# A change to a kernel

A Trainium2 kernel in raw Bass. Each change is traced through the code before it is run; then its result is given, and at the end why.

## The inputs

From the reference program:

~~~python
kernel_name = 'mk_perceiver_d1_seqx_r8_4dff60'
~~~

The reference program's inputs, by name, type and shape:

~~~text
x: float32 [64, 64, 128]
ctx_1024: float32 [64, 128, 128]
L0_xattn_Wq: float32 [128, 128]
L0_xattn_bq: float32 [128]
L0_xattn_Wk: float32 [128, 128]
L0_xattn_bk: float32 [128]
L0_xattn_Wv: float32 [128, 128]
L0_xattn_bv: float32 [128]
L0_xattn_Wo: float32 [128, 128]
L0_xattn_bo: float32 [128]
L0_xattn_gamma: float32 [128]
L0_xattn_beta: float32 [128]
L0_attn_Wq: float32 [128, 128]
L0_attn_bq: float32 [128]
L0_attn_Wk: float32 [128, 128]
L0_attn_bk: float32 [128]
L0_attn_Wv: float32 [128, 128]
L0_attn_bv: float32 [128]
L0_attn_Wo: float32 [128, 128]
L0_attn_bo: float32 [128]
L0_ffn_shared_w1: float32 [512, 128]
L0_ffn_shared_w2: float32 [128, 512]
L0_ffn_experts_w1: float32 [8, 512, 128]
L0_ffn_experts_w2: float32 [8, 128, 512]
L0_ffn_gate_w: float32 [8, 128]
~~~

## The kernel

This version passes the check below. Parts that the changes do not touch are left out, as marked.

~~~python
import numpy as np
import concourse.bass as bass
from concourse import mybir
from contextlib import ExitStack
F32 = mybir.dt.float32
F16 = mybir.dt.float16
BF16 = mybir.dt.bfloat16
U32 = mybir.dt.uint32
I32 = mybir.dt.int32
ALU = mybir.AluOpType
ACT = mybir.ActivationFunctionType
AX = mybir.AxisListType
B, S, SK, D = 64, 64, 128, 128
HEADS = 16
HD = D // HEADS
P = 128
EPS = 1e-5
E, HID = 8, 512
XSCALE = float(HD) ** -0.5
ASCALE = float(D) ** -0.5
MASKED = -1e30
CONSTS = 57
NT = B * S // P
HALVES = 16
PAIRS = 2
CB = 4
GROUPS = 4
JH = 4
UNITS = PAIRS * GROUPS
VW = 2 * HD + 1
NE = E + 1
CH = HID // P
RING = 4
GT = 4
FG = NT // GT
BEFORE = 6
BT = 2
BR = BT * P
U_N = GT * P
BU = CH // 2
T = B * S
REGION = T + BR
ROW = D + 2
BLOCKS = -(-((2 * T + E * (BR - 1)) // BR) // 8) * 8
LB = 8
N0 = BEFORE * CH
N1 = N0 + BLOCKS * BU
NU = N1 + (FG - BEFORE) * CH
NOWHERE = 1 << 20
ROWS = ["xbq", "xbk", "xbv", "xbo", "abq", "abk", "abv", "abo", "gamma", "beta"]
MATS = ["xWq", "xWk", "xWv", "xWo", "aWq", "aWk", "aWv", "aWo"]
MISC = [("xnT", 0, 1, 0), ("lg", 0, 0, 0), ("qk", 0, -2, 1),
# ... lines 53 to 57 left out
        ("x2T", 6, -3, 1), ("z", 6, -2, 0),
        ("x1T", 7, -1, 1)]
ONCE = ("lg", "rank")
GATE_STEPS = 9
PARTS = ((0, NT - 8), (NT - 8, NT))
PART_STEP = HALVES - 1
SENT = {PART_STEP: (0, 0, 0, 0, 0, 0, 1, 1), PART_STEP + 1: (2, 2, 2, 1, 0, 0, 3, 0), PART_STEP + 2: (0, 0, 4, 4, 4, 3, 3, 0)}
assert PARTS[0][1] <= 2 * (PART_STEP - 3)
WEIGHTS_FROM = HALVES * 8 + 2
LAG = 2
ON_POOL = (1, 4, 6)
WSCALE = 256.0
SLOT_OF = {n: s for n, s, _, _ in MISC}
def valid(h):
    return not isinstance(h, int) or 0 <= h < HALVES
def runs(name, h):
    return valid(h) and (name not in ONCE or isinstance(h, int) and h == PART_STEP)
def need(eng, sem, value):
    if not isinstance(value, int) or value > 0:
        eng.wait_ge(sem, value)
def perceiver(nc, x, ctx, mats, rows, sw1, sw2, ew1, ew2, gate_w, out):
    es = ExitStack()
    with es:
        def sb(name, shape, dt=F32):
            return es.enter_context(nc.sbuf_tensor(name, shape, dt))
        def sem(name):
            return es.enter_context(nc.semaphore(name))
        attention = ExitStack()
        def asb(name, shape, dt=F32):
            return attention.enter_context(nc.sbuf_tensor(name, shape, dt))
# ... lines 88 to 109 left out
        before = sb("before", [P, P], F16)
        ones16 = sb("ones16", [P, P], F16)
        region = sb("region", [P, E])
        block_no = sb("block_no", [1, BLOCKS + 1])
        block_no_i = sb("block_no_i", [1, BLOCKS + 1], I32)
        fills = sb("fills", [1, T // BR])
        fills_i = sb("fills_i", [1, T // BR], I32)
        upto = sb("upto", [1, E, E])
# ... lines 118 to 137 left out
        load = sb("load", [1, E])
        fill = sb("fill", [1, E, T // BR])
        nblocks = sb("nblocks", [1, E])
        last_block = sb("last_block", [1, E])
        t88 = sb("t88", [1, E, E])
        passed = sb("passed", [1, BLOCKS + 1, E])
        t408 = sb("t408", [1, BLOCKS + 1, E])
        b_exp = sb("b_exp", [1, BLOCKS + 1])
        b_row = sb("b_row", [1, BLOCKS + 1])
        b_first = sb("b_first", [1, BLOCKS + 1])
        w_col = sb("w_col", [1, BLOCKS + 1], I32)
        row0 = sb("row0", [1, BLOCKS + 1], I32)
        pad0 = sb("pad0", [1, E], I32)
        mat_in = asb("mat_in", [P, len(MATS), D])
        WT = asb("WT", [P, len(MATS), D])
        ctx_in = asb("ctx_in", [P, 2, CB, D])
        mv = asb("mv", [P, 4, 2, 2])
        st = asb("st", [P, 4, 2, 6])
        rstd = asb("rstd", [P, 4, 2])
        vpe = asb("vpe", [P, 4, 2])
        xn = asb("xn", [P, 2, D])
        xnT_sb = asb("xnT_sb", [P, 2 * P])
        cT = asb("cT", [P, CB * SK])
        q32 = asb("q32", [P, 2 * P])
        q_hi = asb("q_hi", [P, 2 * P], F16)
        q_lo = asb("q_lo", [P, 2 * P])
# ... lines 164 to 175 left out
        OT = asb("OT", [P, 2 * P])
# ... lines 177 to 184 left out
        QT = asb("QT", [P, 2 * P])
        KT = asb("KT", [P, 2 * P])
# ... lines 187 to 189 left out
        nbias = asb("nbias", [P, 2])
        rs = asb("rs", [P, 2])
        rrs = asb("rrs", [P, 2])
        P2 = asb("P2", [P, 2, P])
        P2T = asb("P2T", [P, 2 * P])
        AT = asb("AT", [P, 2 * P])
        x2n = asb("x2n", [P, 2, D])
        attention.close()
        h32 = [sb(f"h32_{r}", [P, U_N]) for r in range(RING)]
        h_hi = [sb(f"h_hi{r}", [P, U_N], F16) for r in range(RING)]
        h_lo = [sb(f"h_lo{r}", [P, U_N], F16) for r in range(RING)]
        xrow = [sb(f"xrow{r}", [P, BT, ROW]) for r in range(LB)]
        xT_hi = [sb(f"xT_hi{r}", [P, BR], F16) for r in range(2)]
# ... lines 203 to 205 left out
        listed = nc.dram_tensor("listed", (E * REGION + BR, ROW), F32).ap()
        results = nc.dram_tensor("results", (2 * T, D), F32).ap()
        bank = [es.enter_context(nc.psum_tensor(f"bank{n}", [P, 512], F32)) for n in range(8)]
# ... lines 209 to 212 left out
        XB = {n: X_ps[b] for n, _, _, b in MISC}
# ... lines 214 to 224 left out
        ev = {n: sem(f"ev_{n}") for n in SLOT_OF}
        m_done, max_done = sem("m_done"), sem("max_done")
        t_done, exp_done = sem("t_done"), sem("exp_done")
# ... lines 228 to 231 left out
        LN = ["x", "y", "x1", "x2"]
# ... lines 233 to 240 left out
        wt_pe, wt_hi, wt_lo = sem("wt_pe"), sem("wt_hi"), sem("wt_lo")
        lg_ev, gate_step, gate_exp = sem("lg_ev"), sem("gate_step"), sem("gate_exp")
        u_done, silu_done, hhi_done, hlo_done = sem("u_done"), sem("silu_done"), sem("hhi_done"), sem("hlo_done")
        d_done, y_done = sem("d_done"), sem("y_done")
        picked, placed, padded = sem("picked"), sem("placed"), sem("padded")
        table, tables_ready = sem("table"), sem("tables_ready")
# ... lines 247 to 258 left out
        def two_tiles(h):
            return slice(2 * h, 2 * h + 2) if isinstance(h, int) else bass.ds(h * 2, 2)
        def one_tile(h, t):
            return slice(2 * h + t, 2 * h + t + 1) if isinstance(h, int) else bass.ds(h * 2 + t, 1)
        def half_cols(h):
            return slice(2 * P * h, 2 * P * (h + 1)) if isinstance(h, int) else bass.ds(h * (2 * P), 2 * P)
        def all_steps(eng, step):
            for h in range(-2, 4):
                step(h, h % 2)
            with eng.Fori(2, (HALVES - 2) // 2) as i:
                step(i * 2, 0)
                step(i * 2 + 1, 1)
            for h in range(HALVES - 2, HALVES + 3):
                step(h, h % 2)
        def beside(h, s):
            return s if isinstance(h, int) and h == PART_STEP else None
        def weight_of(h, s):
            n = h * UNITS + s - WEIGHTS_FROM if isinstance(h, int) else -1
            return n if 0 <= n < 2 * NE else None
        def low_of(h, s):
            if s in ON_POOL:
                return p_lo_pool, h * len(ON_POOL) + ON_POOL.index(s) + 1
            others = [n for n in range(UNITS) if n not in ON_POOL]
            return p_lo_dve, h * len(others) + others.index(s) + 1
        def low_part(eng, h, s):
            eng.wait_ge(p_hi_done, UNITS * h + s + 1)
            need(eng, v_done, UNITS * h + s - 3)
            eng.tensor_tensor(p_lo[:, s % 4, :], p32[:, s % 2, :], p_hi[:, s % 4, :],
                              ALU.subtract).then_inc(low_of(h, s)[0], 1)
        def bank_free(eng, name, h):
            at = [n for n, *_ in MISC].index(name)
            own = MISC[at][3]
            for back in list(range(at - 1, -1, -1)) + list(range(len(MISC) - 1, at, -1)):
                n, _, rel, b = MISC[back]
                hh = h + rel - (1 if back > at else 0)
                if b == own and runs(n, hh):
                    eng.wait_ge(ev[n], 1 if n in ONCE else (hh + 1) * (2 if n == "z" else 1))
                    return
        def one(n):
            return slice(n, n + 1) if isinstance(n, int) else bass.ds(n, 1)
# ... lines 299 to 302 left out
            def load(h, r):
                tiles = two_tiles(h)
                batches = slice(CB * h, CB * h + CB) if isinstance(h, int) else bass.ds(h * CB, CB)
                need(sp, x_in, 16 * h)
                sp.dma_start(x_all[:, tiles, :], x_v[:, tiles, :]).then_inc(x_in, 16)
                need(sp, mm["ctxT"], h - 1)
                need(sp, ctx_loaded, 16 * h)
                sp.dma_start(ctx_in[:, r, :, :],
                             ctx_v[:, batches, :]).then_inc(ctx_loaded, 16)
# ... lines 312 to 333 left out
            def fetch(i):
                for b in range(LB):
                    need(sp, scattered[b % RING], i * (32 * LB // RING) + 32 * (b // RING - 1))
                    first = sp.value_load(row0[0:1, one(i * LB + b)], min_val=0, max_val=E * REGION)
                    sp.dma_start(xrow[b][:, :, :], listed[bass.ds(first, BR), :].rearrange("(a p) d -> p a d", p=P)
                                 ).then_inc(loaded[b], 16)
# ... lines 340 to 358 left out
        def _(pool):
# ... lines 360 to 403 left out
            def root(n, h):
                i = LN.index(n)
                pool.wait_ge(stat[n], h * 4 + 4)
                need(pool, normed[n], h * 2)
                pool.tensor_tensor(vpe[:, i, :], mv[:, i, :, 1], eps2[:, :], ALU.add).then_inc(vpe_done[n], 1)
                pool.wait_ge(vpe_done[n], h + 1)
                pool.tensor_tensor(rstd[:, i, :], vpe[:, i, :], minus_half[:, :], ALU.pow).then_inc(rstd_done[n], 1)
            def send(part, m):
                t0, t1 = PARTS[part]
                n, t = m // (t1 - t0), t0 + m % (t1 - t0)
                if m == 0:
                    pool.wait_ge(rows_full, t1 // 2)
                if t == t0:
                    pool.wait_ge(placed, 2 * part + 1 + n)
                pool.indirect_dma_start(out=listed[:, :], out_offset=bass.IndirectOffsetOnAxis(ap=row_no[:, n, t:t + 1], axis=0),
                                        in_=rows_of[:, t, n, :], in_offset=None).then_inc(listed_done, 16)
            sent = [0]
            def step(h, r):
                for s in range(UNITS):
                    for m in range(SENT[h][s] if isinstance(h, int) and h in SENT else 0):
                        send(0, sent[0])
                        sent[0] += 1
                    back, hb = (s - 1) % UNITS, h if s else h - 1
                    if back in ON_POOL and valid(hb):
                        low_part(pool, hb, back)
                    if s == 2 and valid(h + 2):
                        root("x", h + 2)
                    if s == 3 and valid(h + 1):
                        pool.wait_ge(q_ready, h + 2)
                        pool.wait_ge(ev["q"], h + 2)
                        need(pool, qm_lo_ready, h + 1)
                        pool.tensor_tensor(q_lo[:, :], q32[:, :], q_hi[:, :], ALU.subtract).then_inc(qlo_full, 1)
                        pool.wait_ge(qlo_full, h + 2)
                        need(pool, t_done, UNITS * h)
                        pool.tensor_tensor(qm_lo[1 - r][:, :, :, :],
                                           q_lo[:, :].rearrange("p (b q) -> p b q", q=S).unsqueeze(2).broadcast_to([P, CB, JH, S]),
                                           head_mask[:, :].unsqueeze(1).unsqueeze(3).broadcast_to([P, CB, JH, S]),
                                           ALU.mult).then_inc(qm_lo_ready, 1)
                    if s == 4 and valid(h - 1):
                        root("y", h - 1)
                        pool.wait_ge(normed["y"], (h - 1) * 2 + 2)
                        pool.tensor_tensor(yg[:, :, :], yn[:, :, :],
                                           bcast[:, 2:3, :].broadcast_to([P, 2, D]), ALU.mult).then_inc(yg_done, 1)
                        pool.wait_ge(yg_done, h)
                        pool.wait_ge(xb_done, h)
                        need(pool, x2_done, (h - 2) * 2)
                        need(pool, normed["x1"], (h - 2) * 2)
                        pool.tensor_tensor(x1[1 - r][:, :, :], yg[:, :, :], xb[:, :, :], ALU.add).then_inc(x1_done, 1)
                    if s == 5 and valid(h - 1):
                        root("x1", h - 1)
                        pool.wait_ge(x1_done, h)
                        pool.tensor_tensor(x1b[1 - r][:, :, :], x1[1 - r][:, :, :],
                                           bcast[:, 1:2, :].broadcast_to([P, 2, D]), ALU.add).then_inc(x1b_done, 1)
                    if s == 0 and valid(h - 3):
                        root("x2", h - 3)
                    if s == 7 and valid(h):
                        pool.wait_ge(x_in, (h + 1) * 16)
                        need(pool, x1_done, h)
                        pool.tensor_tensor(xb[:, :, :], x_all[:, two_tiles(h), :],
                                           bcast[:, 3:4, :].broadcast_to([P, 2, D]), ALU.add).then_inc(xb_done, 1)
            pool.wait_ge(setup_dve, 3)
            all_steps(pool, step)
            for m in range(sent[0], 2 * (PARTS[0][1] - PARTS[0][0])):
                send(0, m)
            for m in range(2 * (PARTS[1][1] - PARTS[1][0])):
                send(1, m)
            def scatter(i):
                for b in range(LB):
                    pool.wait_ge(y_done, i * LB + BEFORE + b + 1)
                    need(pool, block_seen, i * LB + b)
                    pool.tensor_tensor(wait_mark[:, :], eps2[:, 0:1], eps2[:, 0:1], ALU.add).then_inc(block_seen, 1)
                    for t in range(BT):
                        pool.indirect_dma_start(out=results[:, :],
                                                out_offset=bass.IndirectOffsetOnAxis(ap=xrow[b][:, t, D:D + 1].bitcast(U32), axis=0),
                                                in_=y_sb[b % RING][:, t, :], in_offset=None,
                                                bounds_check=2 * T - 1, oob_is_err=False).then_inc(scattered[b % RING], 16)
# ... lines 480 to 482 left out
            for g in range(0, FG, 2):
                pool.wait_ge(yt_loaded[0], 32 * (g // 2 + 1))
                pool.tensor_tensor(yt[0][:, 0, :, :], yt[0][:, 0, :, :], yt[0][:, 1, :, :],
                                   ALU.add).then_inc(yt_summed, 1)
        @block.scalar
        def _(act):
# ... lines 489 to 500 left out
            def col(name):
                n = ROWS.index(name)
                return vec[:, n:n + 1]
            def weights_hi(n):
                act.wait_ge(wt_pe, n + 1)
                dst = (W1_hi, W2_hi)[n % 2]
                act.activation(dst[:, n // 2 * HID:n // 2 * HID + HID], W_ps[n % 4][:, :], ACT.Copy, scale=WSCALE).then_inc(wt_hi, 1)
            def second_weight(part):
                tiles = slice(*PARTS[part])
                act.wait_ge(gate_step, GATE_STEPS * part + 1)
                act.activation(gtmp[:, tiles], g12[:, tiles, 0], ACT.Exp).then_inc(gate_exp, 1)
            def evacuate(name, h, dst, src, func=ACT.Copy, **kw):
                act.wait_ge(mm[name], h + 1)
                act.activation(dst, src, func, **kw).then_inc(ev[name], 1)
            def step(h, r):
                a, b, c, d = h + 1, h - 1, h - 2, h - 3
                for s in range(UNITS):
# ... lines 518 to 580 left out
                    if s == 6 and valid(d):
                        act.wait_ge(mm["x2T"], d + 1)
                        act.activation(x2T_hi[:, half_cols(d)], XB["x2T"][:, 0:2 * P], ACT.Copy).then_inc(x2T_hi_done, 1)
                    if s == 7 and valid(b):
                        need(act, mm["v2"], b)
                        evacuate("x1T", b, x1T_sb[:, :], XB["x1T"][:, 0:2 * P])
                    if beside(h, s) == 2:
                        second_weight(0)
                    if weight_of(h, s) is not None:
                        weights_hi(weight_of(h, s))
            all_steps(act, step)
            second_weight(1)
            def unit(n, k):
                act.wait_ge(u_done, n + 1)
                need(act, hlo_done, n - RING + 1)
                act.activation(h32[k % RING][:, :], U_ps[k % RING][:, :], ACT.Silu, scale=1.0 / WSCALE).then_inc(silu_done, 1)
                act.wait_ge(silu_done, n + 1)
                need(act, d_done, n - RING + 1)
                act.activation(h_hi[k % RING][:, :], h32[k % RING][:, :], ACT.Copy).then_inc(hhi_done, 1)
            def block_in(j, b):
                act.wait_ge(xT_pe, j + 1)
                if not isinstance(j, int) or j > 1:
                    act.wait_ge(u_done, j * BU + (N0 - 2 * BU + BU))
                act.activation(xT_hi[b % 2][:, :], X_ps[b % 2][:, 0:BR], ACT.Copy).then_inc(xT_hi_done, 1)
            def routed(i, end):
                for b in range(LB):
                    for q in range(BU):
                        unit(i * (LB * BU) + N0 + b * BU + q, b * BU + q)
                        if q == 0 and not (end and b == LB - 1):
                            block_in(i * LB + b + 1, b + 1)
            for n in range(N0):
                unit(n, n)
                if n == N0 - BU:
                    block_in(0, 0)
            routed(0, False)
            with act.Fori(1, BLOCKS // LB - 1) as i:
                routed(i, False)
# ... lines 618 to 621 left out
        def _(dve):
            dve.wait_ge(consts_pool, CONSTS)
            dve.tensor_reduce(head_mask[:, :], head_sel[:, :, :].rearrange("p a j -> p j a"), AX.X,
                              ALU.add).then_inc(setup_dve, 1)
            dve.tensor_scalar(neg_ident[:, :], ident[:, :], -1.0, None, ALU.mult).then_inc(setup_dve, 1)
            dve.wait_ge(setup_ev, 3)
            dve.tensor_scalar(gate_hi[:, :], gateT, WSCALE, None, ALU.mult).then_inc(gate_split, 1)
            dve.wait_ge(gate_split, 1)
            dve.scalar_tensor_tensor(gate_lo[:, :], gateT, WSCALE, gate_hi[:, :], ALU.mult, ALU.subtract).then_inc(gate_split, 1)
            dve.wait_ge(setup_ev, 4)
            dve.wait_ge(setup_pe, 5)
            dve.tensor_tensor(bcast[:, 0:2, :], bcast[:, 0:2, :],
                              X_ps[0][:, 0:2 * D].rearrange("p (n d) -> p n d", d=D), ALU.add).then_inc(setup_dve, 1)
            def statistics(n, h, src):
                i = LN.index(n)
                need(dve, normed[n], h * 2)
                dve.memset(scratch[:, 2 * i:2 * i + 1], 0.0)
                for t in range(2):
                    dve.bn_stats(st[:, i, t, :], src[:, t, :]).then_inc(stat[n], 1)
                dve.wait_ge(stat[n], h * 4 + 2)
                dve.memset(scratch[:, 2 * i + 1:2 * i + 2], 0.0)
                for t in range(2):
                    dve.bn_aggr(mv[:, i, t, :], st[:, i, t, :]).then_inc(stat[n], 1)
            def normalise(n, h, src, dst):
                i = LN.index(n)
                dve.wait_ge(rstd_done[n], h + 1)
                dve.wait_ge(stat[n], h * 4 + 4)
                for t in range(2):
                    dve.tensor_scalar(dst[:, t, :], src[:, t, :], mv[:, i, t, 0:1], rstd[:, i, t:t + 1],
                                      ALU.subtract, ALU.mult).then_inc(normed[n], 1)
            def weights_lo(n):
                dve.wait_ge(wt_hi, n + 1)
                part = slice(n // 2 * HID, n // 2 * HID + HID)
                dve.scalar_tensor_tensor((W1_lo, W2_lo)[n % 2][:, part], W_ps[n % 4][:, :], WSCALE, (W1_hi, W2_hi)[n % 2][:, part],
                                         ALU.mult, ALU.subtract).then_inc(wt_lo, 1)
            def route(part, stage):
                t0, t1 = PARTS[part]
                nt = t1 - t0
                tiles = slice(t0, t1)
                base = GATE_STEPS * part
                logs = 2 * (PARTS[0][1] - PARTS[0][0]) * part
                if stage == 0:
                    dve.wait_ge(mm["lg"], part + 1)
                    dve.tensor_scalar(lg[:, tiles, :], G_ps[:, t0 * E:t1 * E].rearrange("p (t e) -> p t e", e=E),
                                      1.0 / WSCALE, None, ALU.mult).then_inc(ev["lg"], 1)
                    dve.wait_ge(ev["lg"], part + 1)
                    for t in range(t0, t1):
                        dve.max(top[:, t, :], lg[:, t, :]).then_inc(lg_ev, 1)
                if stage == 1:
                    dve.wait_ge(lg_ev, logs + nt)
                    dve.tensor_tensor(g12[:, tiles, 0], top[:, tiles, 1], top[:, tiles, 0], ALU.subtract).then_inc(gate_step, 1)
                    for t in range(t0, t1):
                        dve.max_index(idx[:, t, :], top[:, t, :], lg[:, t, :]).then_inc(lg_ev, 1)
                    dve.wait_ge(lg_ev, logs + 2 * nt)
                    dve.tensor_copy(idxf[:, tiles, :], idx[:, tiles, 0:2]).then_inc(gate_step, 1)
                if stage == 2:
                    dve.wait_ge(gate_exp, part + 1)
                    dve.tensor_scalar(g12[:, tiles, 1], gtmp[:, tiles], 1.0, None, ALU.add).then_inc(gate_step, 1)
                    dve.wait_ge(gate_step, base + 3)
                    dve.reciprocal(g12[:, tiles, 0], g12[:, tiles, 1]).then_inc(gate_step, 1)
                    dve.wait_ge(gate_step, base + 4)
                    dve.tensor_tensor(g12[:, tiles, 1], g12[:, tiles, 0], gtmp[:, tiles], ALU.mult).then_inc(gate_step, 1)
                if stage == 3:
                    dve.wait_ge(gate_step, base + 5)
                    for n in range(2):
                        dve.tensor_scalar(rows_of[:, tiles, n, D + 1:D + 2], g12[:, tiles, n:n + 1], 1.0 / WSCALE, None,
                                          ALU.mult).then_inc(gate_step, 1)
                        dve.tensor_tensor(chosen[n][:, tiles, :], iota8[:, :].unsqueeze(1).broadcast_to([P, nt, E]),
                                          idxf[:, tiles, n].unsqueeze(2).broadcast_to([P, nt, E]), ALU.is_equal).then_inc(gate_step, 1)
                    dve.wait_ge(gate_step, base + 9)
                    dve.tensor_tensor(either[:, tiles, :], chosen[0][:, tiles, :], chosen[1][:, tiles, :], ALU.add).then_inc(picked, 1)
                    dve.wait_ge(picked, 2 * part + 1)
                    with nc.allow_low_precision(reason="counts up to a part's tiles are exact"):
                        dve.tensor_reduce(per_tile[:, part, :], either[:, tiles, :].rearrange("p t e -> p e t"), AX.X,
                                          ALU.add).then_inc(picked, 1)
                if stage == 5:
                    dve.wait_ge(mm["rank"], part + 1)
                    dve.tensor_tensor(row_at[:, tiles, :], R_ps[:, t0 * E:t1 * E].rearrange("p (t e) -> p t e", e=E),
                                      region[:, :].unsqueeze(1).broadcast_to([P, nt, E]), ALU.add).then_inc(ev["rank"], 1)
                    if part == 1:
                        dve.tensor_copy(load[:, :], R_ps[0:1, NT * E:NT * E + E]).then_inc(table, 1)
                    dve.wait_ge(ev["rank"], part + 1)
                    for n in range(2):
                        need(dve, row_step, 4 * part + 2 * n)
                        dve.tensor_tensor(row_pick[:, tiles, :], row_at[:, tiles, :], chosen[n][:, tiles, :], ALU.mult).then_inc(row_step, 1)
                        dve.wait_ge(row_step, 4 * part + 2 * n + 1)
                        dve.tensor_reduce(row_f[:, tiles, n], row_pick[:, tiles, :], AX.X, ALU.add).then_inc(row_step, 1)
                        dve.wait_ge(row_step, 4 * part + 2 * n + 2)
                        dve.tensor_copy(row_no[:, n, tiles], row_f[:, tiles, n]).then_inc(placed, 1)
# ... lines 711 to 724 left out
            def step(h, r):
                a, b, c, d = h + 1, h - 1, h - 2, h - 3
                for s in range(UNITS):
# ... lines 728 to 795 left out
                    if s == 6 and valid(d):
                        dve.wait_ge(x2T_hi_done, d + 1)
                        dve.tensor_tensor(x2T_lo[:, half_cols(d)], XB["x2T"][:, 0:2 * P],
                                          x2T_hi[:, half_cols(d)], ALU.subtract).then_inc(ev["x2T"], 1)
                    if s == 6 and valid(c):
                        dve.wait_ge(mm["z"], c + 1)
# ... lines 802 to 810 left out
                        normalise("x", h + 2, x_all[:, two_tiles(h + 2), :], xn)
                    if s == 7 and valid(c):
                        dve.wait_ge(x2_done, 2 * c + 2)
                        statistics("x2", c, x_all[:, two_tiles(c), :])
                    if beside(h, s) is not None and s < 6:
                        route(0, s)
                    if weight_of(h, s) is not None:
                        weights_lo(weight_of(h, s))
            all_steps(dve, step)
            for stage in range(6):
                route(1, stage)
            dve.wait_ge(table, 1)
            dve.tensor_tensor(fill[:, :, :], load[:, :].unsqueeze(2).broadcast_to([1, E, T // BR]),
                              fills[:, :].unsqueeze(1).broadcast_to([1, E, T // BR]), ALU.is_gt).then_inc(table, 1)
            dve.tensor_tensor(pad0[:, :], load[:, :], region[0:1, :], ALU.add).then_inc(tables_ready, 1)
            dve.wait_ge(table, 2)
            dve.tensor_reduce(nblocks[:, :], fill[:, :, :], AX.X, ALU.add).then_inc(table, 1)
            dve.wait_ge(table, 3)
            dve.tensor_tensor(t88[:, :, :], nblocks[:, :].unsqueeze(1).broadcast_to([1, E, E]), upto[:, :, :],
                              ALU.mult).then_inc(table, 1)
            dve.wait_ge(table, 4)
            dve.tensor_reduce(last_block[:, :], t88[:, :, :], AX.X, ALU.add).then_inc(table, 1)
            dve.wait_ge(table, 5)
            dve.tensor_tensor(passed[:, :, :], block_no[:, :].unsqueeze(2).broadcast_to([1, BLOCKS + 1, E]),
                              last_block[:, :].unsqueeze(1).broadcast_to([1, BLOCKS + 1, E]), ALU.is_ge).then_inc(table, 1)
            dve.wait_ge(table, 6)
            dve.tensor_reduce(b_exp[:, :], passed[:, :, :], AX.X, ALU.add).then_inc(table, 1)
            dve.tensor_tensor(t408[:, :, :], passed[:, :, :], nblocks[:, :].unsqueeze(1).broadcast_to([1, BLOCKS + 1, E]),
                              ALU.mult).then_inc(table, 1)
            dve.wait_ge(table, 8)
            dve.tensor_reduce(b_first[:, :], t408[:, :, :], AX.X, ALU.add).then_inc(table, 1)
            dve.tensor_scalar(w_col[:, :], b_exp[:, :], float(HID), None, ALU.mult).then_inc(tables_ready, 1)
            dve.wait_ge(table, 9)
            dve.tensor_tensor(b_row[:, :], block_no[:, :], b_first[:, :], ALU.subtract).then_inc(table, 1)
            dve.wait_ge(table, 10)
            dve.tensor_scalar(b_first[:, :], b_exp[:, :], float(REGION), None, ALU.mult).then_inc(table, 1)
            dve.wait_ge(table, 11)
            dve.scalar_tensor_tensor(b_row[:, :], b_row[:, :], float(BR), b_first[:, :], ALU.mult, ALU.add).then_inc(table, 1)
            dve.wait_ge(table, 12)
            dve.tensor_scalar(row0[:, :], b_row[:, :], float(E * REGION), None, ALU.min).then_inc(tables_ready, 1)
            def unit(n, k):
                dve.wait_ge(hhi_done, n + 1)
                need(dve, d_done, n - RING + 1)
                dve.tensor_tensor(h_lo[k % RING][:, :], h32[k % RING][:, :], h_hi[k % RING][:, :],
                                  ALU.subtract).then_inc(hlo_done, 1)
            def block_in(j, b):
                dve.wait_ge(xT_hi_done, j + 1)
                dve.tensor_tensor(xT_lo[b % 2][:, :], X_ps[b % 2][:, 0:BR], xT_hi[b % 2][:, :],
                                  ALU.subtract).then_inc(xT_lo_done, 1)
            def block_out(i, b):
                dve.wait_ge(d_done, i * (LB * BU) + N0 + b * BU + BU)
                need(dve, scattered[b % RING], i * (32 * LB // RING) + 32 * (b // RING))
                for t in range(BT):
                    last = dve.tensor_scalar(y_sb[b % RING][:, t, :], Y_ps[b % 2][:, t * D:t * D + D],
                                             xrow[b][:, t, D + 1:D + 2], None, ALU.mult)
                last.then_inc(y_done, 1)
            def shared_out(g):
                dve.wait_ge(d_done, (g + 1) * CH if g < BEFORE else N1 + (g - BEFORE + 1) * CH)
                tiles = x_all[:, g * GT:g * GT + GT, :]
                dve.scalar_tensor_tensor(tiles, Y_ps[g % 2][:, :].rearrange("p (t d) -> p t d", d=D), 1.0 / WSCALE, tiles,
                                         ALU.mult, ALU.add).then_inc(y_done, 1)
            def routed_in(g):
                buf = yt[g % 2]
                if g % 2 == 0:
                    dve.wait_ge(yt_summed, g // 2 + 1)
                else:
                    dve.wait_ge(yt_loaded[1], 32 * (g // 2 + 1))
                    dve.tensor_tensor(buf[:, 0, :, :], buf[:, 0, :, :], buf[:, 1, :, :], ALU.add).then_inc(odd_summed, 1)
                    dve.wait_ge(odd_summed, g // 2 + 1)
                dve.wait_ge(y_done, g + 1 + (BLOCKS if g >= BEFORE else 0))
                tiles = x_all[:, g * GT:g * GT + GT, :]
                dve.tensor_tensor(tiles, tiles, buf[:, 0, :, :], ALU.add).then_inc(routed_added, 1)
            def routed(i, first, end):
                for b in range(LB):
                    for q in range(BU):
                        unit(i * (LB * BU) + N0 + b * BU + q, b * BU + q)
                        if q == 0:
                            if not (end and b == LB - 1):
                                block_in(i * LB + b + 1, b + 1)
                            if first and b == 0:
                                shared_out(BEFORE - 1)
                            else:
                                block_out(i if b else i - 1, (b - 1) % LB)
            for n in range(N0):
                unit(n, n)
                if n == N0 - BU:
                    block_in(0, 0)
                if n % CH == 0 and n > 0:
                    shared_out(n // CH - 1)
            routed(0, True, False)
            with dve.Fori(1, BLOCKS // LB - 1) as i:
                routed(i, False, False)
            routed(BLOCKS // LB - 1, False, True)
            adds = {N1 + CH + 1: (0, 1), N1 + CH + 2: (2, 3), N1 + CH + 3: (4, 5, 6)}
            for n in range(N1, NU):
# ... lines 906 to 915 left out
        def _(pe):
# ... lines 917 to 938 left out
            def W(name):
                return WT[:, MATS.index(name), :]
# ... lines 941 to 1003 left out
            def logits(part):
                for t in range(*PARTS[part]):
                    for n, (xx, g) in enumerate(((x2T_hi, gate_hi), (x2T_hi, gate_lo), (x2T_lo, gate_hi))):
                        last = pe.matmul(G_ps[:, t * E:t * E + E], xx[:, t * P:t * P + P], g[:, :],
                                         start=(n == 0), stop=(n == 2))
                last.then_inc(mm["lg"], 1)
            def ranks(part):
                t0, t1 = PARTS[part]
                pe.wait_ge(picked, 2 * part + 2)
                pe.matmul(R_ps[:, t0 * E:t1 * E], before[:, :], either[:, t0:t1, :].rearrange("p t e -> p (t e)"),
                          start=True, stop=False)
                for t in range(t0, t1 - 1):
                    last = pe.matmul(R_ps[:, (t + 1) * E:t1 * E], ones16[:, :],
                                     either[:, t:t + 1, :].broadcast_to([P, t1 - 1 - t, E]), start=False,
                                     stop=(part == 0 and t == t1 - 2))
                if part == 1:
                    pe.matmul(R_ps[:, t0 * E:t1 * E], ones16[:, :], per_tile[:, 0:1, :].broadcast_to([P, t1 - t0, E]),
                              start=False, stop=True)
                    for n in range(2):
                        last = pe.matmul(R_ps[:, NT * E:NT * E + E], ones16[:, :], per_tile[:, n, :],
                                         start=(n == 0), stop=(n == 1))
                last.then_inc(mm["rank"], 1)
            def weights(n):
                pe.wait_ge(w_loaded[n % 4], 16 * (n // 4 + 1))
                need(pe, wt_lo, n - 3)
                if n < 4:
                    pe.wait_ge(max_done, UNITS * HALVES)
                    pe.wait_ge(norm_done, PAIRS * HALVES)
                for c in range(CH):
                    last = pe.transpose(W_ps[n % 4][:, c * P:c * P + P], w_in[:, n % 4, c, :], ident[:, :])
                last.then_inc(wt_pe, 1)
            def step(h, r):
                parity["a"] = 1 - r
                for s in range(UNITS):
# ... lines 1038 to 1091 left out
                    for name, slot, rel, _ in MISC:
                        if slot == s and runs(name, h + rel):
                            bank_free(pe, name, h)
                            if name == "lg":
                                pe.wait_ge(gate_split, 2)
                                pe.wait_ge(ev["x2T"], PARTS[0][1] // 2)
                                logits(0)
                            elif name == "rank":
                                ranks(0)
                            else:
                                shared_bank(name, h + rel)
                    if weight_of(h, s) is not None:
                        weights(weight_of(h, s))
            all_steps(pe, step)
            for name in ("x2T", "x1T", "z"):
                pe.wait_ge(ev[name], HALVES)
            logits(1)
            ranks(1)
            pe.wait_ge(wt_lo, 2 * NE)
            pe.wait_ge(table, 1)
            pe.wait_ge(ev["rank"], 2)
            def up(n, k, w, xx, width):
                need(pe, silu_done, n - RING + 1)
                for c in range(U_N // width):
                    for m, (ww, part) in enumerate(((W1_hi, 0), (W1_hi, 1), (W1_lo, 0))):
                        last = pe.matmul(U_ps[k % RING][:, c * width:c * width + width], ww[:, w(c)], xx[part],
                                         start=(m == 0), stop=(m == 2))
                last.then_inc(u_done, 1)
            def down(n, k, w, y, width, first, end):
                pe.wait_ge(hhi_done, n + 1)
                pe.wait_ge(hlo_done, n + 1)
                chunks, tiles = U_N // width, width // P
                for c in range(chunks):
                    for t in range(tiles):
                        cols = slice(c * width + t * P, c * width + t * P + P)
                        for m, (hh, ww) in enumerate(((h_hi, W2_hi), (h_hi, W2_lo), (h_lo, W2_hi))):
                            last = pe.matmul(y[:, t * D:t * D + D], hh[k % RING][:, cols], ww[:, w(c)],
                                             start=(first and c == 0 and t == 0 and m == 0),
                                             stop=(end and c == chunks - 1 and t == tiles - 1 and m == 2))
                last.then_inc(d_done, 1)
            def shared_up(n):
                g, c = (n // CH) if n < N0 else BEFORE + (n - N1) // CH, n % CH
                tokens = slice(g * GT * P, (g + 1) * GT * P)
                up(n, n, lambda _: slice(E * HID + c * P, E * HID + c * P + P), (x2T_hi[:, tokens], x2T_lo[:, tokens]), U_N)
            def shared_down(n):
                g, c = (n // CH) if n < N0 else BEFORE + (n - N1) // CH, n % CH
                if c == 0:
                    need(pe, y_done, g - 1 + (BLOCKS if n >= N1 else 0))
                down(n, n, lambda _: slice(E * HID + c * P, E * HID + c * P + P), Y_ps[g % 2], U_N, c == 0, c == CH - 1)
            def block_rows(j, b, i):
                need(pe, xT_lo_done, j - 1)
                pe.wait_ge(loaded[b % LB], (i + b // LB) * 16 + 16)
                for t in range(BT):
                    last = pe.transpose(X_ps[b % 2][:, t * P:t * P + P], xrow[b % LB][:, t, 0:D], ident[:, :])
                last.then_inc(xT_pe, 1)
            def weights_of(j):
                return pe.value_load(w_col[0:1, one(j)], min_val=0, max_val=E * HID)
            def routed_up(i, b, q, col):
                j = i * LB + b
                if q == 0:
                    pe.wait_ge(xT_hi_done, j + 1)
                    pe.wait_ge(xT_lo_done, j + 1)
                up(i * (LB * BU) + N0 + b * BU + q, b * BU + q, lambda c: bass.ds(col + (q * BU + c) * P, P),
                   (xT_hi[b % 2][:, :], xT_lo[b % 2][:, :]), BR)
            def routed_down(i, b, q, col):
                if q == 0:
                    pe.wait_ge(y_done, i * LB + BEFORE + b - 1)
                down(i * (LB * BU) + N0 + b * BU + q, b * BU + q, lambda c: bass.ds(col + (q * BU + c) * P, P),
                     Y_ps[b % 2], BR, q == 0, q == BU - 1)
            def routed(i, end):
                col = weights_of(i * LB)
                for b in range(LB):
                    final = end and b == LB - 1
                    ahead = None if final else weights_of(i * LB + b + 1)
                    for q in range(BU):
                        if final:
                            shared_up(N1 + q)
                        else:
                            routed_up(i, b + 1, q, ahead)
                        if q == 0 and not (end and b >= LB - 2):
                            block_rows(i * LB + b + 2, b + 2, i)
                        routed_down(i, b, q, col)
                    col = ahead
            for n in range(BU):
                shared_up(n)
            for n in range(N0):
                if n < N0 - BU:
                    shared_up(n + BU)
                else:
                    if n == N0 - BU:
                        pe.wait_ge(tables_ready, 2)
                        ahead = weights_of(0)
                    routed_up(0, 0, n - (N0 - BU), ahead)
                if n == N0 - 2 * BU:
                    block_rows(0, 0, 0)
                if n == N0 - BU:
                    block_rows(1, 1, 0)
                shared_down(n)
            routed(0, False)
            with pe.Fori(1, BLOCKS // LB - 1) as i:
                routed(i, False)
            routed(BLOCKS // LB - 1, True)
            for n in range(N1, NU):
                if n + BU < NU:
# ... lines 1196 to 1198 left out
_NAMES = {"xWq": "L0_xattn_Wq", "xWk": "L0_xattn_Wk", "xWv": "L0_xattn_Wv", "xWo": "L0_xattn_Wo",
# ... lines 1200 to 1203 left out
def kernel(**inputs):
# ... lines 1205 to 1208 left out
    for name, a in inputs.items():
        a = np.ascontiguousarray(a)
        arrays["in_" + name] = a
        aps[name] = nc.dram_tensor("in_" + name, a.shape, mybir.dt.from_np(a.dtype), kind="ExternalInput").ap()
    out = nc.dram_tensor("out_0", (B, S, D), F32, kind="ExternalOutput").ap()
# ... lines 1214 to 1219 left out
~~~

## The check

Each version is built for the chip and then run in the instruction-level simulator with its race detector on. The run must end, and the outputs must be finite and agree with the reference within bounds. A version can fail by a data race, a semaphore race, a deadlock, NaN or inf, wrong values, a read of memory that it has not written, or a refusal by the build. The simulator fills memory that was never written with NaN and refuses most reads of bytes that still belong to an earlier tile.

## Change 1, to the kernel above

~~~diff
--- before.py
+++ after.py
@@ -33,6 +33,7 @@
 RING = 4
 GT = 4
 FG = NT // GT
+EARLY = 3
 BEFORE = 6
 BT = 2
 BR = BT * P
@@ -61,7 +62,7 @@
 GATE_STEPS = 9
 PARTS = ((0, NT - 8), (NT - 8, NT))
 PART_STEP = HALVES - 1
-SENT = {PART_STEP: (0, 0, 0, 0, 0, 0, 1, 1), PART_STEP + 1: (2, 2, 2, 1, 0, 0, 3, 0), PART_STEP + 2: (0, 0, 4, 4, 4, 3, 3, 0)}
+SENT = {PART_STEP: (0, 0, 0, 0, 0, 0, 1, 1), PART_STEP + 1: (2, 2, 2, 1, 0, 0, 3, 0), PART_STEP + 2: (0, 0, 4, 4, 4, 3, 0, 0)}
 assert PARTS[0][1] <= 2 * (PART_STEP - 3)
 WEIGHTS_FROM = HALVES * 8 + 2
 LAG = 2
@@ -262,19 +263,24 @@
             return slice(2 * h + t, 2 * h + t + 1) if isinstance(h, int) else bass.ds(h * 2 + t, 1)
         def half_cols(h):
             return slice(2 * P * h, 2 * P * (h + 1)) if isinstance(h, int) else bass.ds(h * (2 * P), 2 * P)
-        def all_steps(eng, step):
+        def most_steps(eng, step):
             for h in range(-2, 4):
                 step(h, h % 2)
             with eng.Fori(2, (HALVES - 2) // 2) as i:
                 step(i * 2, 0)
                 step(i * 2 + 1, 1)
-            for h in range(HALVES - 2, HALVES + 3):
+            for h in range(HALVES - 2, HALVES + 2):
                 step(h, h % 2)
         def beside(h, s):
             return s if isinstance(h, int) and h == PART_STEP else None
-        def weight_of(h, s):
+        def weights_at(h, s):
             n = h * UNITS + s - WEIGHTS_FROM if isinstance(h, int) else -1
-            return n if 0 <= n < 2 * NE else None
+            slots = (HALVES + 2) * UNITS - WEIGHTS_FROM
+            twice = 2 * NE - slots
+            if not 0 <= n < slots:
+                return range(0)
+            n2 = n - (slots - twice)
+            return range(n, n + 1) if n2 < 0 else range(slots - twice + 2 * n2, slots - twice + 2 * n2 + 2)
         def low_of(h, s):
             if s in ON_POOL:
                 return p_lo_pool, h * len(ON_POOL) + ON_POOL.index(s) + 1
@@ -462,7 +468,8 @@
                         pool.tensor_tensor(xb[:, :, :], x_all[:, two_tiles(h), :],
                                            bcast[:, 3:4, :].broadcast_to([P, 2, D]), ALU.add).then_inc(xb_done, 1)
             pool.wait_ge(setup_dve, 3)
-            all_steps(pool, step)
+            most_steps(pool, step)
+            step(HALVES + 2, 0)
             for m in range(sent[0], 2 * (PARTS[0][1] - PARTS[0][0])):
                 send(0, m)
             for m in range(2 * (PARTS[1][1] - PARTS[1][0])):
@@ -586,10 +593,8 @@
                         evacuate("x1T", b, x1T_sb[:, :], XB["x1T"][:, 0:2 * P])
                     if beside(h, s) == 2:
                         second_weight(0)
-                    if weight_of(h, s) is not None:
-                        weights_hi(weight_of(h, s))
-            all_steps(act, step)
-            second_weight(1)
+                    for n in weights_at(h, s):
+                        weights_hi(n)
             def unit(n, k):
                 act.wait_ge(u_done, n + 1)
                 need(act, hlo_done, n - RING + 1)
@@ -608,7 +613,12 @@
                         unit(i * (LB * BU) + N0 + b * BU + q, b * BU + q)
                         if q == 0 and not (end and b == LB - 1):
                             block_in(i * LB + b + 1, b + 1)
-            for n in range(N0):
+            most_steps(act, step)
+            for n in range(EARLY * CH):
+                unit(n, n)
+            step(HALVES + 2, 0)
+            second_weight(1)
+            for n in range(EARLY * CH, N0):
                 unit(n, n)
                 if n == N0 - BU:
                     block_in(0, 0)
@@ -814,40 +824,8 @@
                         statistics("x2", c, x_all[:, two_tiles(c), :])
                     if beside(h, s) is not None and s < 6:
                         route(0, s)
-                    if weight_of(h, s) is not None:
-                        weights_lo(weight_of(h, s))
-            all_steps(dve, step)
-            for stage in range(6):
-                route(1, stage)
-            dve.wait_ge(table, 1)
-            dve.tensor_tensor(fill[:, :, :], load[:, :].unsqueeze(2).broadcast_to([1, E, T // BR]),
-                              fills[:, :].unsqueeze(1).broadcast_to([1, E, T // BR]), ALU.is_gt).then_inc(table, 1)
-            dve.tensor_tensor(pad0[:, :], load[:, :], region[0:1, :], ALU.add).then_inc(tables_ready, 1)
-            dve.wait_ge(table, 2)
-            dve.tensor_reduce(nblocks[:, :], fill[:, :, :], AX.X, ALU.add).then_inc(table, 1)
-            dve.wait_ge(table, 3)
-            dve.tensor_tensor(t88[:, :, :], nblocks[:, :].unsqueeze(1).broadcast_to([1, E, E]), upto[:, :, :],
-                              ALU.mult).then_inc(table, 1)
-            dve.wait_ge(table, 4)
-            dve.tensor_reduce(last_block[:, :], t88[:, :, :], AX.X, ALU.add).then_inc(table, 1)
-            dve.wait_ge(table, 5)
-            dve.tensor_tensor(passed[:, :, :], block_no[:, :].unsqueeze(2).broadcast_to([1, BLOCKS + 1, E]),
-                              last_block[:, :].unsqueeze(1).broadcast_to([1, BLOCKS + 1, E]), ALU.is_ge).then_inc(table, 1)
-            dve.wait_ge(table, 6)
-            dve.tensor_reduce(b_exp[:, :], passed[:, :, :], AX.X, ALU.add).then_inc(table, 1)
-            dve.tensor_tensor(t408[:, :, :], passed[:, :, :], nblocks[:, :].unsqueeze(1).broadcast_to([1, BLOCKS + 1, E]),
-                              ALU.mult).then_inc(table, 1)
-            dve.wait_ge(table, 8)
-            dve.tensor_reduce(b_first[:, :], t408[:, :, :], AX.X, ALU.add).then_inc(table, 1)
-            dve.tensor_scalar(w_col[:, :], b_exp[:, :], float(HID), None, ALU.mult).then_inc(tables_ready, 1)
-            dve.wait_ge(table, 9)
-            dve.tensor_tensor(b_row[:, :], block_no[:, :], b_first[:, :], ALU.subtract).then_inc(table, 1)
-            dve.wait_ge(table, 10)
-            dve.tensor_scalar(b_first[:, :], b_exp[:, :], float(REGION), None, ALU.mult).then_inc(table, 1)
-            dve.wait_ge(table, 11)
-            dve.scalar_tensor_tensor(b_row[:, :], b_row[:, :], float(BR), b_first[:, :], ALU.mult, ALU.add).then_inc(table, 1)
-            dve.wait_ge(table, 12)
-            dve.tensor_scalar(row0[:, :], b_row[:, :], float(E * REGION), None, ALU.min).then_inc(tables_ready, 1)
+                    for n in weights_at(h, s):
+                        weights_lo(n)
             def unit(n, k):
                 dve.wait_ge(hhi_done, n + 1)
                 need(dve, d_done, n - RING + 1)
@@ -891,12 +869,48 @@
                                 shared_out(BEFORE - 1)
                             else:
                                 block_out(i if b else i - 1, (b - 1) % LB)
-            for n in range(N0):
-                unit(n, n)
-                if n == N0 - BU:
-                    block_in(0, 0)
-                if n % CH == 0 and n > 0:
-                    shared_out(n // CH - 1)
+            def shared_before(first, end):
+                for n in range(first, end):
+                    unit(n, n)
+                    if n == N0 - BU:
+                        block_in(0, 0)
+                    if n % CH == 0 and n > 0:
+                        shared_out(n // CH - 1)
+            most_steps(dve, step)
+            shared_before(0, EARLY * CH)
+            step(HALVES + 2, 0)
+            for stage in range(6):
+                route(1, stage)
+            dve.wait_ge(table, 1)
+            dve.tensor_tensor(fill[:, :, :], load[:, :].unsqueeze(2).broadcast_to([1, E, T // BR]),
+                              fills[:, :].unsqueeze(1).broadcast_to([1, E, T // BR]), ALU.is_gt).then_inc(table, 1)
+            dve.tensor_tensor(pad0[:, :], load[:, :], region[0:1, :], ALU.add).then_inc(tables_ready, 1)
+            dve.wait_ge(table, 2)
+            dve.tensor_reduce(nblocks[:, :], fill[:, :, :], AX.X, ALU.add).then_inc(table, 1)
+            dve.wait_ge(table, 3)
+            dve.tensor_tensor(t88[:, :, :], nblocks[:, :].unsqueeze(1).broadcast_to([1, E, E]), upto[:, :, :],
+                              ALU.mult).then_inc(table, 1)
+            dve.wait_ge(table, 4)
+            dve.tensor_reduce(last_block[:, :], t88[:, :, :], AX.X, ALU.add).then_inc(table, 1)
+            dve.wait_ge(table, 5)
+            dve.tensor_tensor(passed[:, :, :], block_no[:, :].unsqueeze(2).broadcast_to([1, BLOCKS + 1, E]),
+                              last_block[:, :].unsqueeze(1).broadcast_to([1, BLOCKS + 1, E]), ALU.is_ge).then_inc(table, 1)
+            dve.wait_ge(table, 6)
+            dve.tensor_reduce(b_exp[:, :], passed[:, :, :], AX.X, ALU.add).then_inc(table, 1)
+            dve.tensor_tensor(t408[:, :, :], passed[:, :, :], nblocks[:, :].unsqueeze(1).broadcast_to([1, BLOCKS + 1, E]),
+                              ALU.mult).then_inc(table, 1)
+            dve.wait_ge(table, 8)
+            dve.tensor_reduce(b_first[:, :], t408[:, :, :], AX.X, ALU.add).then_inc(table, 1)
+            dve.tensor_scalar(w_col[:, :], b_exp[:, :], float(HID), None, ALU.mult).then_inc(tables_ready, 1)
+            dve.wait_ge(table, 9)
+            dve.tensor_tensor(b_row[:, :], block_no[:, :], b_first[:, :], ALU.subtract).then_inc(table, 1)
+            dve.wait_ge(table, 10)
+            dve.tensor_scalar(b_first[:, :], b_exp[:, :], float(REGION), None, ALU.mult).then_inc(table, 1)
+            dve.wait_ge(table, 11)
+            dve.scalar_tensor_tensor(b_row[:, :], b_row[:, :], float(BR), b_first[:, :], ALU.mult, ALU.add).then_inc(table, 1)
+            dve.wait_ge(table, 12)
+            dve.tensor_scalar(row0[:, :], b_row[:, :], float(E * REGION), None, ALU.min).then_inc(tables_ready, 1)
+            shared_before(EARLY * CH, N0)
             routed(0, True, False)
             with dve.Fori(1, BLOCKS // LB - 1) as i:
                 routed(i, False, False)
@@ -1100,16 +1114,8 @@
                                 ranks(0)
                             else:
                                 shared_bank(name, h + rel)
-                    if weight_of(h, s) is not None:
-                        weights(weight_of(h, s))
-            all_steps(pe, step)
-            for name in ("x2T", "x1T", "z"):
-                pe.wait_ge(ev[name], HALVES)
-            logits(1)
-            ranks(1)
-            pe.wait_ge(wt_lo, 2 * NE)
-            pe.wait_ge(table, 1)
-            pe.wait_ge(ev["rank"], 2)
+                    for n in weights_at(h, s):
+                        weights(n)
             def up(n, k, w, xx, width):
                 need(pe, silu_done, n - RING + 1)
                 for c in range(U_N // width):
@@ -1172,21 +1178,34 @@
                             block_rows(i * LB + b + 2, b + 2, i)
                         routed_down(i, b, q, col)
                     col = ahead
+            def shared_before(first, end):
+                for n in range(first, end):
+                    if n < N0 - BU:
+                        shared_up(n + BU)
+                    else:
+                        if n == N0 - BU:
+                            pe.wait_ge(tables_ready, 2)
+                            ahead = weights_of(0)
+                        routed_up(0, 0, n - (N0 - BU), ahead)
+                    if n == N0 - 2 * BU:
+                        pe.wait_ge(table, 1)
+                        pe.wait_ge(ev["rank"], 2)
+                        block_rows(0, 0, 0)
+                    if n == N0 - BU:
+                        block_rows(1, 1, 0)
+                    shared_down(n)
+            most_steps(pe, step)
+            pe.wait_ge(exp_done, UNITS * HALVES)
+            pe.wait_ge(wt_lo, 2 * NE)
             for n in range(BU):
                 shared_up(n)
-            for n in range(N0):
-                if n < N0 - BU:
-                    shared_up(n + BU)
-                else:
-                    if n == N0 - BU:
-                        pe.wait_ge(tables_ready, 2)
-                        ahead = weights_of(0)
-                    routed_up(0, 0, n - (N0 - BU), ahead)
-                if n == N0 - 2 * BU:
-                    block_rows(0, 0, 0)
-                if n == N0 - BU:
-                    block_rows(1, 1, 0)
-                shared_down(n)
+            shared_before(0, EARLY * CH)
+            step(HALVES + 2, 0)
+            for name in ("x2T", "x1T", "z"):
+                pe.wait_ge(ev[name], HALVES)
+            logits(1)
+            ranks(1)
+            shared_before(EARLY * CH, N0)
             routed(0, False)
             with pe.Fori(1, BLOCKS // LB - 1) as i:
                 routed(i, False)
~~~

### Trace

1. The hunks in the diff's order.
   - `EARLY = 3` is added. The last `SENT` row loses its 3 at s=6.
   - `all_steps` becomes `most_steps`, ending at h=17.
   - `weight_of` becomes `weights_at`, a range per slot (`W_ps`, `wt_pe`, `wt_hi`, `wt_lo`).
   - Pool runs `most_steps`, then `step(18, 0)`, then the remaining sends.
   - ACT runs units 0..11 (`h32`, `h_hi`) between `most_steps` and `step(18, 0)`, then `second_weight(1)`, then the rest.
   - DVE does the same with `shared_before(0, 12)` (`h_lo`, `x_all`). Route part 1 and the tables now come after it.
   - PE waits for `exp_done` 128 and `wt_lo` 18, runs ups 0..13 and downs 0..11 (`U_ps`, `Y_ps`), then `step(18, 0)`, `logits(1)` and `ranks(1)`. The `table` and `ev["rank"]` waits move in front of `block_rows(0, 0, 0)`.

2. Sends. `SENT` used to sum to 2 + 10 + 18 = 30 and now gives 27. Part 0 has 24 tiles, so 48 sends. The tail loop is `range(sent[0], 48)`, so it issues 21 instead of 18. Every m from 0 to 47 is still issued once, in order. Closed.

3. Weights. `slots` = 144 - 130 = 14 and `twice` = 4. Slot n=0 is (16, 2); n=9 gives {9}; n=10 gives {10, 11}; n=11 gives {12, 13}; n=12 gives {14, 15}; n=13, at (17, 7), gives {16, 17}. All 18 are covered once.
   Can PE deadlock on `need(pe, wt_lo, n - 3)`? Weights 11 needs 8 lows, all done in DVE slots up to (17, 1). Weights 13 needs 10, done by (17, 3). Weights 15 needs 12, done by (17, 4). Weights 17 needs 14, done by (17, 5). Each is in an earlier slot, so no cycle arises here.

4. Progress through the early units. PE `shared_up(13)` needs `silu_done` 10, which is ACT unit 9. ACT unit 9 needs `hlo_done` 6 and `d_done` 6. `shared_down(8)` has g=2 and needs `y_done` 1, given by DVE `shared_out(0)` at its n=4. `shared_down(12)` needs `y_done` 2, given at DVE n=8. `shared_out(2)` falls at n=12, in the later part on DVE, and only needs `d_done` 12. The three engines all put `step(18)` after unit 11, so the orders agree and no deadlock appears.

5. Inputs of the early ups. Units up to 13 reach group 3, tokens up to 2047, which are x2T halves 0..7. Before `logits(0)` PE waited for `ev["x2T"]` ≥ `PARTS[0][1] // 2` = 12, so these halves are written and visible. The weights are covered by `wt_lo` ≥ 18. `shared_out(0)` and `shared_out(1)` touch x_all tiles 0..7, while `step(18)` concerns half 15, tiles 30 and 31. Closed.

6. PSUM. `step(18)` still has x2T for half 15, on `X_ps[1]`. `block_rows` writes `X_ps`, and the waits for `table` and rank now stand directly in front of its first call, at n=20. The maps of `G_ps`, `R_ps`, `U_ps` and `Y_ps` are left out, so nothing is rested on them.

7. SBUF. The `asb` tensors are released by `attention.close()`, and the very next allocations are `h32`, `h_hi`, `h_lo`. Do the early units write bytes that `step(18)` still needs? Offsets are counted from the start of `mat_in`:
   - `mat_in` is 8*128*4 = 4096 B, at 0..4095. `WT` is the same size, at 4096..8191. `ctx_in` is 2*4*128*4 = 4096 B, at 8192..12287.
   - `mv` is 64 B at 12288..12351; `st` is 192 B up to 12543; `rstd` is 32 B up to 12575; `vpe` is 32 B up to 12607; `xn` follows.
   - `h32` is four times 2048 B, at 0..8191. `h_hi` is four times 1024 B, at 8192..12287. `h_lo0` is 1024 B, at 12288..13311.
   So with the freed space reused in the printed order, `h_lo[0]` lies exactly over `mv`, `st`, `rstd`, `vpe` and the start of `xn`. Small padding does not move `mv` out of it, since all the tensors before it have round sizes.

8. Who still uses `mv` after DVE's unit 0? At h=17, s=7, c=15, DVE runs `statistics("x2", 15, ...)`, which writes `mv[:, 3, :, :]` and raises `stat["x2"]` to 64. That is the end of `most_steps`. The next DVE work is `shared_before(0, 12)`, whose `unit(0, 0)` writes all of `h_lo[0]`. Pool's `step(18, 0)` runs `root("x2", 15)` at s=0: it waits for `stat["x2"]` ≥ 64, reads `mv[:, 3, :, 1]`, writes `vpe[:, 3, :]`, then writes `rstd[:, 3, :]`.

9. Does anything order Pool's root with DVE's unit 0? `unit(0)` on DVE waits for `hhi_done` ≥ 1. That comes from ACT after `silu_done` and `u_done`, hence from PE after `exp_done` 128 and `wt_lo` 18. All of those concern attention up to half 15 and the weights; `wt_lo` 18 is itself raised by DVE straight after those statistics. None waits for `vpe_done["x2"]` or `rstd_done["x2"]` at 16, which only Pool's `step(18)` raises. In the other direction, Pool's root waits for `stat` and `vpe_done` only, not for `hlo_done`. The write of `h_lo[0]` and Pool's read of `mv` and writes of `vpe` and `rstd` are therefore unordered.

10. Was the passing code held by a line? There, `all_steps(dve, step)` contained h=18, whose x2 work follows `rstd_done["x2"]`, before any `unit`. Units started only afterwards, so the overlay was safe. The change removes that order while the allocations are untouched.

11. Consequence beyond the race. Units 0, 4 and 8 all write `h_lo[0]` before DVE reaches `step(18)`. The x2 normalisation reads the mean `mv[:, 3, t, 0:1]` and `rstd` for half 15; the exact call is in left-out lines, but `normalise` takes those operands. The mean's bytes would then be f16 pairs of an FFN residue. `x2n` lies later in the attention area, past the 16384 B of the h buffers; it may meet `xrow`, whose loads wait in left-out SP lines.

12. Forecast. The operands are the same kinds as before, so a build refusal is unlikely, and no wait cycle shows. The first fault to be met is the unordered pair on the bytes of `h_lo[0]` against `mv`/`vpe`/`rstd`, between DVE and Pool, which the detector sees on any schedule. Wrong values or NaN for half 15 rank behind it.

Verdict before the run: it fails with a data race (chance of passing: 4 in 100).

### Result

The version failed with a data race.

~~~text
RaceCondition: Single-core race (core 0)
WRITE(h_lo0) without proper synchronization with prior op READ(mv) which is Pool instruction #361, but this WRITE is only synchronized with Pool instructions through #345.
Prior Instruction I-1245 :  PL TensorTensor wait:S[normed_x2]>=30 out=[dt.float32@vpe_set+6:[[8, 128], [1, 2]]] in=[dt.float32@mv_set+13:[[16, 128], [2, 2]], dt.float32@eps2_set:[[2, 128], [1, 2]]] op=AluOpType.add  update:S[vpe_x2]++1
Current Instruction I-4655 : DVE TensorTensor wait:S[hhi_done]>=1 out=[dt.float16@h_lo0_set:[[512, 128], [1, 512]]] in=[dt.float32@h32_0_set:[[512, 128], [1, 512]], dt.float16@h_hi0_set:[[512, 128], [1, 512]]] op=AluOpType.subtract  update:S[hlo_done]++1
~~~

## Trying a fix

Steps 7 to 9 found this: `h_lo0` over `mv`, DVE I-4655 against Pool I-1245, whose `normed_x2` >= 30 is half 15's root; Pool #361 lies past #345. A repair must keep `mv`, `rstd` and `vpe` off the h buffers; moving them behind `x2n` costs no space.

~~~diff
--- before.py
+++ after.py
@@ -153,8 +153,5 @@
         WT = asb("WT", [P, len(MATS), D])
         ctx_in = asb("ctx_in", [P, 2, CB, D])
-        mv = asb("mv", [P, 4, 2, 2])
         st = asb("st", [P, 4, 2, 6])
-        rstd = asb("rstd", [P, 4, 2])
-        vpe = asb("vpe", [P, 4, 2])
         xn = asb("xn", [P, 2, D])
         xnT_sb = asb("xnT_sb", [P, 2 * P])
@@ -196,4 +193,7 @@
         AT = asb("AT", [P, 2 * P])
         x2n = asb("x2n", [P, 2, D])
+        mv = asb("mv", [P, 4, 2, 2])
+        rstd = asb("rstd", [P, 4, 2])
+        vpe = asb("vpe", [P, 4, 2])
         attention.close()
         h32 = [sb(f"h32_{r}", [P, U_N]) for r in range(RING)]
~~~

The h buffers take 16384 B; they now meet `mat_in`, `WT`, `ctx_in`, `st`, `xn`, `xnT_sb` and part of `cT`, none needed by `step(18)`. The space total stays. The moved tensors may meet `xrow` or later buffers, which likely fill only after the tables, hence after half 15 is normalised. The main risk is a PSUM conflict in left-out bank maps, with `logits(1)` and `ranks(1)` now behind early units. A pass is the likelier outcome. Chance of passing: 83 in 100.

The patched version passed the check.

The patch cures the fault: `mv`, `rstd` and `vpe` no longer lie under `h_lo0`, and no wait or step order of the change is given up. `st` still meets `h_lo0`, but in the printed lines DVE alone uses it, and last before it raises `wt_lo` to 18, which PE waits for ahead of the early units. The try's "must" holds only while the early units stay in front of `step(18)`: ordering that step's last use of the three tensors before DVE's unit 0, as the passing kernel did, would also remove the race. Whether the moved tensors fall under later buffers rests on left-out lines. That `step(18)` needs none of the tensors still under the h buffers rests partly on left-out lines too. The pass shows no race or PSUM fault in the simulator; the patched version was not run on a chip.

## Why change 1 failed

The rule comes from the allocation lines and the message: bytes freed by `attention.close()` and reused need an order between the last accesses of the old tensors, reads and writes alike, and the new writer. In the passing kernel `all_steps(dve, step)`, with its wait on `rstd_done["x2"]`, ended before any `unit`, and that gave the order after Pool's accesses.

A chip is exposed to the same fault. The Trainium skill's architecture page says engines run in parallel, ordered only by semaphores, and calls unsynchronised access to the same memory a real hazard.

The trace in hindsight. The forecast was right. Steps 7 to 9 decided it, and the byte count there is correct.

Step 8 is false in "The next DVE work is `shared_before(0, 12)`": slot (17, 7) still runs `weights_lo(16)` and `weights_lo(17)`, as step 9 itself implies.

Step 9 is false in "Pool's root waits for `stat` and `vpe_done` only": `root` also has `need(pool, normed[n], h * 2)`. Neither changes the finding.

Step 11's wrong mean relied on a left-out call and was not reached by the failing run. Its doubt about `x2n` was a guess; the patched version leaves `x2n` in the freed area and passes.

The failing run settles that the freed space is reused as step 7 assumed, at least for `mv` under `h_lo0`.

To carry over. When work that writes buffers laid over a freed allocation is moved ahead of the old phase's last step, list the old tensors which that step still uses, on every engine, and add up their byte offsets against the new buffers. For each overlap, find what orders every last read and write of the old tensor before the new writer: a wait, an explicit drain, or a chain of these and program order.
